# A change to a kernel

A Trainium2 kernel in raw Bass. Each change is traced through the code before it is run; then its result is given, and at the end why.

## The inputs

From the reference program:

~~~python
kernel_name = 'mk_seq_postln_d2_jaxref_r8_551b4a'
~~~

The reference program's inputs, by name, type and shape:

~~~text
L0_attn_x: float32 [4, 1024, 128]
L0_attn_W_dq: float32 [64, 128]
L0_attn_W_uq: float32 [128, 64]
L0_attn_W_dkv: float32 [64, 128]
L0_attn_W_uk: float32 [128, 64]
L0_attn_W_uv: float32 [128, 64]
L0_attn_W_o: float32 [128, 128]
L0_ffn_Wqkv: float32 [6, 128, 3072]
L0_ffn_q_scale: float32 [6, 64]
L0_ffn_k_scale: float32 [6, 64]
L0_ffn_Wo: float32 [6, 1024, 128]
L0_ffn_ln_g: float32 [6, 128]
L0_ffn_ln_b: float32 [6, 128]
L0_ffn_W1: float32 [6, 128, 682]
L0_ffn_b1: float32 [6, 682]
L0_ffn_W2: float32 [6, 341, 128]
L0_ffn_b2: float32 [6, 128]
L1_attn_dw_w: float32 [128, 1, 4]
L1_attn_dw_b: float32 [128]
L1_attn_pw_w: float32 [128, 128]
L1_attn_pw_b: float32 [128]
L1_attn_conv_gamma: float32 [128]
L1_attn_gru_gamma: float32 [128]
L1_attn_ff_gamma: float32 [128]
L1_attn_w_hg: float32 [4, 32, 96]
L1_attn_w_out: float32 [4, 48, 32]
L1_attn_w_gate: float32 [128, 341]
L1_attn_w_value: float32 [128, 341]
L1_attn_w_ff_out: float32 [341, 128]
L1_ffn_wqkv: float32 [2, 128, 1536]
L1_ffn_q_scale: float32 [2, 64]
L1_ffn_k_scale: float32 [2, 64]
L1_ffn_wo: float32 [2, 512, 128]
L1_ffn_ln_g: float32 [2, 128]
L1_ffn_ln_b: float32 [2, 128]
L1_ffn_w1: float32 [2, 128, 682]
L1_ffn_b1: float32 [2, 682]
L1_ffn_w2: float32 [2, 341, 128]
L1_ffn_b2: float32 [2, 128]
~~~

## The kernel

This version passes the check below. Parts that the changes do not touch are left out, as marked.

~~~python
from contextlib import ExitStack
import numpy as np
import concourse.bass as bass
from concourse import mybir
F32 = mybir.dt.float32
BF16 = mybir.dt.bfloat16
ALU = mybir.AluOpType
ACT = mybir.ActivationFunctionType
AX_X = mybir.AxisListType.X
ds = bass.ds
P = 128
SEQS, SEQ = 4, 1024
TOK = SEQS * SEQ
TILES = SEQ // P
HALF = 512
X0 = P
PAD = 3 * P
HD = 64
GH = 8
GW = GH * HD
SCRATCH = 10 * 1024
ARENA = 27 * 1024
LEAD = 4
# ... lines 24 to 26 left out
HC = [114, 114, 113]
HO = [0, 114, 228]
NORM_EPS = 1e-5
MLA_HEADS, MLA_HD, MLA_LAT = 16, 8, 64
DI = 48
# ... lines 32 to 34 left out
ROPE_TILES = TILES + AHEAD
def after(n):
    return n + 1 + LEAD
class Machine:
    def __init__(self, nc, ctx):
        self.nc, self.ctx = nc, ctx
        self.sems = []
        self.settled = self.sem("settled")
        sb = self.sb
        self.xa = sb("xa", [P, X0 + TOK + PAD])
        self.xb = sb("xb", [P, X0 + TOK])
        self.xres = sb("xres", [P, X0 + TOK])
        self.hn = sb("hn", [P, TOK + HALF])
        self.ident = sb("ident", [P, P])
# ... lines 49 to 55 stand in the diff
    def sb(self, name, shape, dt=F32):
        return self.ctx.enter_context(self.nc.sbuf_tensor(name, shape, dt))
    def carve(self, at, shape):
        size = int(np.prod(shape[1:]))
        assert at + size <= ARENA
        ap = self.arena[0:shape[0], at:at + size]
        if len(shape) > 2:
            names = "abcd"[:len(shape) - 1]
            ap = ap.rearrange(f"p ({' '.join(names)}) -> p {' '.join(names)}", **dict(zip(names, shape[1:])))
        return ap, at + size
    def sem(self, name):
        s = self.ctx.enter_context(self.nc.semaphore(name))
        self.sems.append(s)
        return s
    def settle(self, eng):
        eng.sem_inc(self.settled, 1)
    def phase_end(self):
# ... lines 73 to 208 stand in the diff
        self.m = m
        self.w1 = m.sb("ffn_w1", [P, 2 * HID])
        self.w2 = m.sb("ffn_w2", [HC[0], 3, P])
        self.vec = m.sb("ffn_vec", [P, 9])
        self.gate, at = m.carve(0, [HC[0], 3, HALF])
        self.u, at = m.carve(at, [HC[0], 3, HALF])
        self.s_load = m.sem("ffn_loaded")
        self.s_gp = m.sem("ffn_gate_products")
# ... lines 217 to 227 left out
    def phase(self, src, dst, func, sp_work=None, pool_work=None):
        nc, m, s = self.m.nc, self.m, self
        CH = TOK // HALF
        avals, gates, down = m.psum[:, 0:3, :], m.psum[:, 3:6, :], m.psum[:, 6, :]
        off = dict(a=0, g=HID)
        with nc.Block() as block:
            if sp_work:
                block.sync(sp_work)
# ... lines 236 to 238 left out
            def _(pe):
                for x in (s.s_gp, s.s_ap, s.s_down):
                    pe.sem_inc(x, LEAD)
                def up(which, bank, n, at):
                    for c in range(3):
# ... lines 244 to 247 left out
                        nc.tensor.matmul(bank[0:HC[c], c, :], s.w1[:, off[which] + HO[c]:off[which] + HO[c] + HC[c]],
                                         m.hn[:, at], start=True, stop=True, skip_group_check=True).then_inc(s.s_gp if which == "g" else s.s_ap, 1)
# ... lines 250 to 260 left out
            def _(act):
                act.preload_act_table(func)
                act.sem_inc(s.s_gate, LEAD)
                with act.Fori(0, CH) as n:
                    for c in range(3):
                        act.wait_ge(s.s_gp, after(3 * n + c))
                        act.wait_ge(s.s_u, after(3 * (n - 1) + c))
                        nc.scalar.activation(s.gate[0:HC[c], c, :], gates[0:HC[c], c, :], func,
                                             bias=s.vec[0:HC[c], 6 + c:7 + c]).then_inc(s.s_gate, 1)
            @block.vector
            def _(dve):
                dve.sem_inc(s.s_u, LEAD)
                dve.sem_inc(s.s_x, LEAD)
                with dve.Fori(0, CH) as n:
                    for c in range(3):
                        dve.wait_ge(s.s_ap, after(3 * n + c))
                        dve.wait_ge(s.s_gate, after(3 * n + c))
                        dve.wait_ge(s.s_down, after(n - 1))
                        nc.vector.scalar_tensor_tensor(s.u[0:HC[c], c, :], avals[0:HC[c], c, :], s.vec[0:HC[c], 3 + c:4 + c],
                                                       s.gate[0:HC[c], c, :], ALU.add, ALU.mult).then_inc(s.s_u, 1)
                    dve.wait_ge(s.s_down, after(n))
                    here = ds(X0 + n * HALF, HALF)
                    nc.vector.scalar_tensor_tensor(dst[:, here], down, s.vec[:, 2:3], src[:, here],
                                                   ALU.add, ALU.add).then_inc(s.s_x, 1)
        m.phase_end()
class Windowed:
# ... lines 287 to 289 left out
        sb, sem, U = m.sb, m.sem, self.U
# ... lines 291 to 299 left out
        self.h, at = m.carve(0, [P, U, P])
        self.sq, at = m.carve(at, [P, 2 * GW])
        self.ssq = sb("att_ssq", [P, 2 * GH])
        self.lnv = sb("att_lnv", [P, 2 * GH])
        self.y0 = sb("att_y0", [P, 2 * GH])
        self.t1 = sb("att_t1", [P, 2 * GH])
        self.t2 = sb("att_t2", [P, 2 * GH])
        self.t3 = sb("att_t3", [P, 2 * GH])
        self.rinv = sb("att_rinv", [P, 2 * GH])
        self.qkn, at = m.carve(at, [P, 2, GW])
        self.qcos, at = m.carve(at, [P, GW])
        self.qsin, at = m.carve(at, [P, GW])
        self.kcos, at = m.carve(at, [P, GW])
        self.ksin, at = m.carve(at, [P, GW])
        self.qr, at = m.carve(at, [P, GW])
        self.kr, at = m.carve(at, [P, GW])
        self.qt, at = m.carve(at, [P, 4, P])
# ... lines 317 to 320 left out
        self.e, at = m.carve(at, [P, 2, GH, P])
        self.et, at = m.carve(at, [P, GH, P])
        self.den = sb("att_den", [P, GH])
        self.rden = sb("att_rden", [P, GH])
        self.ot, at = m.carve(at, [P, 4, P])
# ... lines 326 to 364 left out
    def load(self, sp, wqkv, wo, scale_qk):
        for dst, src in [(self.wqkv[:, 0:wqkv.shape[-1]], wqkv), (self.wo[:, 0:wo.shape[1], :], wo), (self.scale_qk[:, :, :], scale_qk)]:
            sp.dma_start(dst, src).then_inc(self.s_loaded, 16)
# ... lines 368 to 378 left out
    def phase(self, G, W, sp_work=None):
# ... lines 380 to 390 left out
        def heads(ap, d=HD):
            return ap.rearrange("p (h d) -> p h d", d=d)
# ... lines 393 to 409 left out
        def pe_v(pe, n, k):
# ... lines 411 to 413 left out
            nc.tensor.matmul(p_v, s.h[:, tile % NT, :], s.wqkv[:, at:at + GW], start=True, stop=True, skip_group_check=True).then_inc(s.s_v_projected, 1)
# ... lines 415 to 461 left out
        def act_stage(act, bi, j, k):
# ... lines 463 to 469 left out
            nc.scalar.activation(s.h[64:P, slot, 0:1], m.xa[64:P, ds(col - 1, 1)], ACT.Copy,
                                 scale=s.keep[64:P, tile_of(j, k)]).then_inc(s.s_tile_staged, 1)
        def act_squares(act, n):
            act.wait_ge(s.s_q_k_projected, after(n))
            act.wait_ge(s.s_squares_summed, after(n - 1))
            nc.scalar.activation(s.sq[:, :].rearrange("p (a c) -> p a c", a=2), p_qk, ACT.Square).then_inc(s.s_squared, 1)
        def act_guess(act, n):
            act.wait_ge(s.s_sums_clamped, after(n))
            nc.scalar.activation(s.lnv[:, :], s.ssq[:, :], ACT.Ln, scale=2.0 ** 16).then_inc(s.s_sums_ln, 1)
            act.wait_ge(s.s_sums_ln, after(n))
            act.wait_ge(s.s_norm_inverse, after(n - 1))
            nc.scalar.activation(s.y0[:, :], s.lnv[:, :], ACT.Exp, scale=-0.5, bias=8 * float(np.log(2.0))).then_inc(s.s_norm_guess, 1)
        def act_qk(act, n, k):
# ... lines 483 to 485 left out
            src = p_kt.rearrange("p (c t) -> p c t", c=4)
# ... lines 487 to 517 left out
        def cos_sin(eng, j, k, side, cos_b, sin_b, s_cos, s_sin):
            src = s.qkn[:, side, :]
# ... lines 520 to 691 left out
class Banded:
# ... lines 693 to 699 left out
        sb, sem = m.sb, m.sem
# ... lines 701 to 704 left out
        self.h, at = m.carve(0, [P, self.NT, P])
        self.sq, at = m.carve(at, [P, 2 * GW])
        self.cos, at = m.carve(at, [P, 2, GW])
        self.sin, at = m.carve(at, [P, 2, GW])
        self.qkr, at = m.carve(at, [P, 2, 2, GW])
        self.qt, at = m.carve(at, [P, 4, P])
        self.e, at = m.carve(at, [P, 2, 4, P])
        self.et, at = m.carve(at, [P, 4, P])
        self.ot, at = m.carve(at, [P, 4, P])
        assert at <= SCRATCH
        self.ssq, self.lnv, self.y0, self.t1, self.t2, self.t3, self.rinv = att.ssq, att.lnv, att.y0, att.t1, att.t2, att.t3, att.rinv
# ... lines 716 to 750 left out
    def phase(self, sp_work=None):
# ... lines 752 to 764 left out
        def done(eng, sem, n):
            if n >= 0:
                eng.wait_ge(sem, n + 1)
        def shifted(eng, n):
# ... lines 769 to 791 left out
        def pe_scores(pe, n):
# ... lines 793 to 808 left out
            for c in range(4):
                for b in range(NB):
                    even, odd = (b, b - 1) if b % 2 == 0 else (b - 1, b)
                    at, to = k_place(tile, g, even), k_place(tile, g, odd)
                    step = to - at
# ... lines 814 to 872 left out
        def act_guess(act, n):
            done(act, s.s_sums_clamped, n)
            done(act, s.s_guess, n - 1)
            nc.scalar.activation(s.lnv[:, :], s.ssq[:, :], ACT.Ln, scale=2.0 ** 16).then_inc(s.s_sums_ln, 1)
            done(act, s.s_sums_ln, n)
            done(act, s.s_inverse, n - 1)
            nc.scalar.activation(s.y0[:, :], s.lnv[:, :], ACT.Exp, scale=-0.5, bias=8 * float(np.log(2.0))).then_inc(s.s_guess, 1)
        def act_qk(act, n):
# ... lines 881 to 884 left out
            src = p_kt.rearrange("p (c i s t) -> p c i s t", c=4, i=2, s=2)
# ... lines 886 to 901 left out
        def act_out(act, n):
            done(act, s.s_values_weighted, n)
            done(act, s.s_output_projected, n - 1)
            for p in range(2):
                for odd in range(2):
                    dst = s.ot[HD * p:HD * (p + 1), :, :].rearrange("p c (i o t) -> p c i o t", i=2, o=2)[:, :, :, odd, :]
                    src = ps[HD * odd:HD * (odd + 1), 5 + p, GW // 2:GW].rearrange("p (c i t) -> p c i t", c=4, i=2)
                    ins = nc.scalar.activation(dst, src, ACT.Copy)
            ins.then_inc(s.s_output_copied, 1)
        def dve_rope(dve, n):
# ... lines 912 to 914 left out
            src = p_qk.rearrange("p a (h d) -> p a h d", d=HD)
# ... lines 916 to 918 left out
            to = s.sin[:, :, :].rearrange("p a (h d) -> p a h d", d=HD)
# ... lines 920 to 927 left out
        def dve_maxima(dve, n):
# ... lines 929 to 934 left out
            to = s.e[:, n % 2, :, :].rearrange("p c (b t) -> p b c t", b=2)
# ... lines 936 to 995 left out
            def _(sp):
                if sp_work:
                    sp_work(sp)
                for n in range(UNITS):
                    sp_shift(sp, n)
                shifted(sp, UNITS - 2)
                shifted(sp, UNITS - 1)
            @block.tensor
            def _(pe):
                for i in range(-1, UNITS + 3):
                    unit(pe_qk, pe, i + 1)
                    unit(pe_scores, pe, i - 1)
                    unit(pe_project_out, pe, i - 3)
                    unit(pe_transpose_weights, pe, i - 2)
                    unit(pe_v, pe, i)
                    unit(pe_values, pe, i - 2)
                    unit(pe_transpose, pe, i)
# ... lines 1013 to 1028 left out
            def _(dve):
                for i in range(-1, UNITS + 3):
                    unit(dve_maxima, dve, i - 1)
                    unit(dve_add, dve, i - 3)
                    unit(dve_rope, dve, i + 1)
                    unit(dve_sums, dve, i + 1)
                    unit(dve_weight_sums, dve, i - 1)
            @block.gpsimd
            def _(pool):
                for i in range(-1, UNITS + 2):
                    unit(pool_divide, pool, i - 2)
                    unit(pool_newton, pool, i)
                    unit(pool_normalise, pool, i)
                    unit(pool_rotate, pool, i + 1)
                    unit(pool_clamp, pool, i + 1)
        m.phase_end()
class Mla:
# ... lines 1046 to 1056 left out
        sem = m.sem
        self.qs, at = self.wide(0)
        self.ks, at = self.wide(at)
        self.e, at = m.carve(at, [P, 8, HALF])
        self.oc, at = m.carve(at, [P, 2, HALF])
        self.y, at = m.carve(at, [P, TILES, P])
        self.mx0, at = m.carve(at, [P, 16])
        self.mxp, at = m.carve(at, [P, 2, 16])
        self.mx1, at = m.carve(at, [P, 16])
        self.rden, at = m.carve(at, [P, 4, self.HB])
        stage, at = self.bf(at, 2 * HALF)
# ... lines 1068 to 1074 left out
        self.part, top = self.bf(top, 2 * 3 * HALF)
# ... lines 1076 to 1107 left out
        ap, at = self.bf(at, MLA_HEADS // 2 * SEQ)
# ... lines 1109 to 1115 left out
            def _(sp):
                for name in ("dq", "uqT", "dkv", "uk", "uv", "oT"):
                    sp.dma_start(w[name][:, 0:widths.get(name, P)], t["mla_" + name]).then_inc(s.s_weights_loaded, 16)
            @block.tensor
            def _(pe):
                pe.wait_ge(s.s_weights_loaded, 6 * 16)
                for i, (_, a, b) in enumerate(steps):
                    if i:
                        pe.wait_ge(s.s_weights_copied, i)
                    cols = widths.get(a, P)
                    nc.tensor.matmul(m.psum[0:cols, 0, 0:P], w[a][:, 0:cols], w[b][:, 0:P], start=True, stop=True).then_inc(s.s_weights_multiplied, 1)
            @block.vector
            def _(dve):
                for i, (name, a, _) in enumerate(steps):
                    dve.wait_ge(s.s_weights_multiplied, i + 1)
                    nc.vector.tensor_copy(w[name], m.psum[0:widths.get(a, P), 0, 0:P]).then_inc(s.s_weights_copied, 1)
        m.phase_end()
    def projections(self, scratch):
        nc, m, s = self.m.nc, self.m, self
        scale = float(MLA_HD) ** -0.5
        part = s.part.rearrange("p (a i t) -> p a i t", a=2, i=3)
# ... lines 1137 to 1195 left out
            def _(sp):
                sp.sem_inc(s.s_parts_stored, 16 * LEAD)
                with sp.Fori(0, SEQS) as seq:
                    for half in range(2):
                        n = 2 * seq + half
                        sp.wait_ge(s.s_part3, after(n))
                        m.settle(sp)
                        for a in range(2):
                            sp.dma_start(scratch[a][:, :, ds(seq * SEQ + half * HALF, HALF)].rearrange("i p t -> p i t"),
                                         part[:, a, :, :]).then_inc(s.s_parts_stored, 16)
                sp.wait_ge(s.s_parts_stored, 16 * (4 * SEQS + LEAD))
        m.phase_end()
    def attention(self, scratch):
        nc, m, s = self.m.nc, self.m, self
        HB, U, K, SPAN = self.HB, self.UNITS, len(self.QUADS), TILES // 2
# ... lines 1211 to 1214 left out
            def _(dve):
                nc.vector.memset(s.ks[32:64, :, :], 1.0)
                nc.vector.memset(ps[:, self.WEIGH, :], 0.0)
            @block.gpsimd
            def _(pool):
                nc.gpsimd.memset(s.ks[96:P, :, :], 1.0)
# ... lines 1221 to 1252 left out
        def pair(u, hh):
# ... lines 1254 to 1272 left out
        def maximum_mask(pe, u, k, hh):
# ... lines 1274 to 1276 left out
            if hi == i + 1:
                at, rows = (hi - lo - 1) * P, head_rows(hh, 64)
                nc.tensor.matmul(bank(name)[:, at:at + P], unit[rows, 0, :], mask_q[rows, 0, :], start=False, stop=True, skip_group_check=True)
                nc.tensor.matmul(bank(name)[:, at + 64:at + P], unit[rows, 1, :], mask_q[rows, 1, 64:P], start=False, stop=True,
                                 skip_group_check=True).then_inc(s.s_ring_filled, 1)
        def transpose_maxima(pe, u, sb):
# ... lines 1283 to 1288 left out
            src = s.mx1 if sb else s.mx0
# ... lines 1290 to 1317 left out
        def scores_mask(pe, u, k, hh):
            sb, b = self.QUADS[k]
            if b >= SPAN * sb:
                rows = head_rows(hh, 64)
                nc.tensor.matmul(ps[:, 2 + hh, 0:64], unit[rows, 0, :], mask_k[rows, 0, 0:64], start=False, stop=True, skip_group_check=True)
                nc.tensor.matmul(ps[:, 2 + hh, 0:P], unit[rows, 1, :], mask_k[rows, 1, :], start=False, stop=True,
                                 skip_group_check=True).then_inc(s.s_scores, 1)
# ... lines 1325 to 1350 left out
        def reduce_maximum(dve, u, k, hh):
# ... lines 1352 to 1356 left out
            to = s.mxp[:, piece, at:at + 1] if i >= SPAN else s.mx0[:, at:at + 1]
            nc.vector.reduce_max(to, bank(name)[:, 0:width], AX_X).then_inc(s.s_ring_drained, 1)
# ... lines 1359 to 1363 left out
        def divide(dve, a):
# ... lines 1365 to 1372 left out
            to = s.y[:, SPAN * sb:SPAN * (sb + 1), hb * 32:(hb + 1) * 32].rearrange("p i (h d) -> p i h d", d=MLA_HD)
            nc.vector.tensor_tensor(to, ov[:, :, :, 0:MLA_HD], s.rden[:, :, :].unsqueeze(3).to_broadcast([P, SPAN, HB, MLA_HD]),
                                    ALU.mult).then_inc(s.s_ring_drained, 1)
# ... lines 1376 to 1380 left out
        with nc.Block() as block:
            @block.sync
            def _(sp):
                def load_heads(seq, hb):
                    for dst, a, parts in ((s.qs, 0, s.PART_Q), (s.ks, 1, s.PART_K)):
                        for slot, i in enumerate(parts):
                            for p in range(2):
                                at = 64 * p + slot * MLA_HD
                                heads = scratch[a][i, :, seq * SEQ:(seq + 1) * SEQ].rearrange("(j p d) t -> p d j t", p=2, d=MLA_HD)
                                sp.dma_start(dst[at:at + MLA_HD, 2 * hb:2 * hb + 2, :], heads[p, :, 2 * hb:2 * hb + 2, :]).then_inc(s.s_heads_loaded[hb], 16)
# ... lines 1391 to 1407 left out
            def _(pe):
                pe.sem_inc(s.s_ring_filled, LEAD)
                pe.sem_inc(s.s_scores, LEAD)
                pe.sem_inc(s.s_values_weighted, LEAD)
# ... lines 1412 to 1437 left out
            def _(act):
                act.preload_act_table(ACT.Exp)
                act.sem_inc(s.s_exp, LEAD)
                act.sem_inc(s.s_weighed_copied, LEAD)
                act.sem_inc(s.s_shift_staged, LEAD)
# ... lines 1443 to 1457 left out
            def _(dve):
                dve.sem_inc(s.s_ring_drained, LEAD)
                dve.sem_inc(s.s_maxima_joined, LEAD)
                dve.sem_inc(s.s_reciprocals, LEAD)
# ... lines 1462 to 1478 left out
class Gru:
# ... lines 1480 to 1482 left out
        sb, sem = m.sb, m.sem
# ... lines 1484 to 1486 left out
        self.gain, top = m.carve(top, [P, 4])
# ... lines 1488 to 1491 left out
        self.sg, at = m.carve(0, [R, 2, HALF])
        self.a, at = m.carve(at, [R, 2, HALF])
        self.sh, at = m.carve(at, [R, 2, HALF])
        self.g, at = m.carve(at, [R, 2, HALF])
        self.v, at = m.carve(at, [R, 2, HALF])
        self.h, at = m.carve(at, [R, 2, 2, HALF])
# ... lines 1498 to 1510 left out
    def setup(self, t):
        nc, m, s = self.m.nc, self.m, self
        with nc.Block() as block:
            @block.sync
            def _(sp):
                for dst, name in ((s.pwt, "gru_pwT"), (s.cols[:, 0:9], "gru_cols"), (s.w_hg, "gru_hg"), (s.w_out, "gru_out")):
                    sp.dma_start(dst, t[name]).then_inc(s.s_loaded, 16)
            @block.vector
            def _(dve):
                dve.wait_ge(s.s_loaded, 64)
                for j in range(CONV):
                    nc.vector.tensor_scalar(s.taps[:, j, :], s.pwt[:, :], s.cols[:, j:j + 1], None, ALU.mult)
                nc.vector.tensor_scalar(s.gain[:, 0:3], s.cols[:, 6:9], 1.0, None, ALU.add)
                nc.vector.memset(m.hn[:, TOK:TOK + HALF], 0.0)
                dve.wait_ge(s.s_bias_product, 1)
                nc.vector.tensor_tensor(s.cbias[:, :], m.psum[:, 0, 0:1], s.cols[:, 5:6], ALU.add)
            @block.tensor
            def _(pe):
                pe.wait_ge(s.s_loaded, 64)
                nc.tensor.matmul(m.psum[:, 0, 0:1], s.pwt[:, :], s.cols[:, 4:5], start=True, stop=True).then_inc(s.s_bias_product, 1)
        m.phase_end()
    def conv(self):
        nc, m, s = self.m.nc, self.m, self
        with nc.Block() as block:
            @block.tensor
            def _(pe):
                pe.sem_inc(s.s_convolved, LEAD)
                with pe.Fori(0, SEQS) as seq:
                    for half in range(2):
                        n = 2 * seq + half
                        pe.wait_ge(s.s_added, after(n - 2))
                        for j in range(CONV - 1, -1, -1):
                            lag = CONV - 1 - j
                            at = seq * SEQ + half * HALF - lag
                            cut = lag if half == 0 else 0
                            mm = nc.tensor.matmul(m.psum[:, half, cut:HALF], s.taps[:, j, :], m.hn[:, ds(at + cut, HALF - cut)],
                                                  start=lag == 0, stop=True, skip_group_check=True)
                        mm.then_inc(s.s_convolved, 1)
            @block.vector
            def _(dve):
                dve.sem_inc(s.s_added, LEAD)
                with dve.Fori(0, SEQS) as seq:
                    for half in range(2):
                        n = 2 * seq + half
                        here = ds(X0 + seq * SEQ + half * HALF, HALF)
                        dve.wait_ge(s.s_convolved, after(n))
                        nc.vector.scalar_tensor_tensor(m.xb[:, here], m.psum[:, half, :], s.cbias[:, 0:1], m.xa[:, here],
                                                       ALU.add, ALU.add).then_inc(s.s_added, 1)
        m.phase_end()
    def recurrence(self):
        nc, m, s, R = self.m.nc, self.m, self, self.ROWS
        hid, gate, down = m.psum[0:R, 0:2, :], m.psum[0:R, 2:4, :], m.psum[:, 4:6, :]
        with nc.Block() as block:
            @block.tensor
            def _(pe):
                pe.sem_inc(s.s_gates_projected, LEAD)
                pe.sem_inc(s.s_states_projected, LEAD)
# ... lines 1568 to 1586 left out
            def _(act):
                act.preload_act_table(ACT.Sigmoid)
                for x in (s.s_sigmoid_gate, s.s_coefficients, s.s_sigmoid_hidden):
                    act.sem_inc(x, LEAD)
                with act.Fori(0, SEQS * 2) as n:
                    act.wait_ge(s.s_gates_projected, after(n))
                    act.wait_ge(s.s_hidden_floor, after(n - 1))
                    nc.scalar.activation(s.sh[:, :, :], hid, ACT.Sigmoid).then_inc(s.s_sigmoid_hidden, 1)
                    act.wait_ge(s.s_values, after(n - 1))
                    nc.scalar.activation(s.sg[:, :, :], gate, ACT.Sigmoid).then_inc(s.s_sigmoid_gate, 1)
                    act.wait_ge(s.s_states, after(n - 1))
                    nc.scalar.activation(s.a[:, :, :], gate, ACT.Sigmoid, scale=-1.0).then_inc(s.s_coefficients, 1)
            @block.vector
            def _(dve):
                for x in (s.s_hidden_floor, s.s_hidden_value, s.s_values, s.s_states, s.s_added):
                    dve.sem_inc(x, LEAD)
                def add(n, half):
                    dve.wait_ge(s.s_states_projected, after(n))
                    here = ds(X0 + n * HALF, HALF)
                    nc.vector.tensor_tensor(m.xa[:, here], down[:, half, :], m.xb[:, here], ALU.add).then_inc(s.s_added, 1)
                with dve.Fori(0, SEQS) as seq:
                    for half in range(2):
# ... lines 1609 to 1613 left out
                        nc.vector.scalar_tensor_tensor(s.v[:, :, :], hid, 0.0, s.g[:, :, :], ALU.max, ALU.add).then_inc(s.s_hidden_value, 1)
                        dve.wait_ge(s.s_hidden_value, after(n))
                        dve.wait_ge(s.s_sigmoid_gate, after(n))
                        nc.vector.tensor_tensor(s.g[:, :, :], s.v[:, :, :], s.sg[:, :, :], ALU.mult).then_inc(s.s_values, 1)
# ... lines 1618 to 1620 left out
                        dve.wait_ge(s.s_states, after(n - 1))
                        for c in range(2):
                            ins = nc.vector.tensor_tensor_scan(s.h[:, half, c, :], s.a[:, c, :], s.g[:, c, :],
                                                               0.0 if half == 0 else s.h[:, 0, c, HALF - 1:HALF], ALU.mult, ALU.add)
                        ins.then_inc(s.s_states, 1)
                        add(n, half)
        m.phase_end()
def shape_constants():
    f = np.float32
# ... lines 1630 to 1636 stand in the diff
        W = c["window"]
        lag = i[:, None] - i[None, :]
        own = np.where((lag >= 0) & (lag <= W), 0, MASKED)
        prior = np.full((P, ROPE_TILES, HD), OFF)
        prior[0:W, :, 0:W] = np.where(i[:W, None] <= i[None, :W], 0, MASKED)[:, None, :]
        prior[:, [0, TILES]] = OFF
        if W == 32:
            b, k = i // 32, np.arange(HD)
            own = (k[None, :] // 32) == (b[:, None] % 2)
            after_query, before_window = k[None, :] % 32 > i[:, None] % 32, k[None, :] % 32 < i[:, None] % 32
            prior[:, :, :] = np.where(np.where(own, after_query, before_window), MASKED, 0)[:, None, :]
            prior[0:32, [0, TILES], 32:64] = OFF
# ... lines 1649 to 1652 left out
        t = np.arange(SEQ, dtype=f)
        freqs = t[:, None] * inv_freq[None, :]
        base = ((half + f(0.4 * HD)) / f(1.4 * HD)).astype(f)
        power = ((t - f(SEQ // 2)) / f(W // 2)).astype(f)
        scale = (base[None, :] ** power[:, None]).astype(f)
        cos, sin = np.cos(freqs).astype(f), np.sin(freqs).astype(f)
        tabs = []
        for s in (scale * f(8.0), f(1.0) / scale):
            tabs += [np.concatenate([cos * s, cos * s], 1), np.concatenate([-sin * s, sin * s], 1)]
        tab = np.stack(tabs).astype(f).reshape(4, TILES, P, HD).transpose(2, 0, 1, 3)
        out["rope_" + name] = np.ascontiguousarray(np.concatenate([tab, tab[:, :, 0:AHEAD]], 2))
    keep = np.ones((P, ROPE_TILES), f)
    keep[:, [0, TILES]] = 0
    out["keep"] = keep
    causal = np.where(i[:, None] >= i[None, :], 0, MASKED).astype(f)
    halves = np.stack([a.reshape(2, HD, P) for a in (eye, causal, causal.T)])
# ... lines 1669 to 1671 left out
def ffn_vectors(gain, bias, b2, b1):
    import numpy as np
    L = gain.shape[0]
    v = np.zeros((L, P, 9), np.float32)
    v[:, :, 0], v[:, :, 1], v[:, :, 2] = gain, bias, b2
# ... lines 1677 to 1692 left out
def gru_layout(d):
# ... lines 1694 to 1696 left out
    heads, hd = g["w_hg"].shape[0], g["w_hg"].shape[1]
    hg = np.zeros((P, 4, 2 * DI), np.float32)
    wo = np.zeros((2 * DI, 2, P), np.float32)
    for h in range(heads):
        pair, col = h // 2, (h % 2) * DI
        hg[h * hd:(h + 1) * hd, pair, col:col + DI] = g["w_hg"][h, :, 0:DI]
        hg[h * hd:(h + 1) * hd, 2 + pair, col:col + DI] = g["w_hg"][h, :, DI:]
        wo[col:col + DI, pair, h * hd:(h + 1) * hd] = g["w_out"][h]
    return {"gru_pwT": g["pw_w"].T, "gru_cols": cols, "gru_hg": hg, "gru_out": wo,
            "gru_w1": np.concatenate([g["w_value"], g["w_gate"]], 1), "gru_w2": g["w_ff_out"], "gru_vec": np.zeros((P, 9), np.float32)}
def build(nc, t, out, stages=("mla", "L0", "gru", "L1")):
    with ExitStack() as ctx:
        m = Machine(nc, ctx)
        norm, ffn, att, mla, gru = Norm(m), Ffn(m), Windowed(m), Mla(m), Gru(m)
        band = Banded(m, att)
        loaded = ctx.enter_context(nc.semaphore("loaded"))
        stored = ctx.enter_context(nc.semaphore("stored"))
        scratch = nc.dram_tensor("parts", (2, 3, P, TOK), BF16, kind="Internal").ap()
        halves = m.arena[:, 0:6 * P]
        zeroed = m.sem("zeroed")
        with nc.Block() as block:
# ... lines 1718 to 1734 stand in the diff
                nc.vector.memset(m.xb[:, 0:X0], 0.0)
                nc.vector.tensor_copy(mla.halves[:, :, :, :], halves.rearrange("p (a b c) -> p a b c", a=3, b=2))
        m.phase_end()
        masks = P + ROPE_TILES * HD
        def family_arrays(pre):
            return t[pre + "_wqkv"], t[pre + "_wo"].rearrange("l (c p) n -> l p c n", p=P), t[pre + "_scale_qk"]
        def family_load(pre):
            def load(sp):
# ... lines 1743 to 1747 left out
        def windowed_family(pre):
            c = LOCAL[pre]
            G, L = c["groups"], c["layers"]
            def load(layer):
                return lambda sp: att.load(sp, *(ap[ds(layer, 1)][0] for ap in family_arrays(pre)))
            with nc.Block() as block:
                @block.scalar
                def _(act):
                    nc.scalar.activation(att.mask[:, :], m.hn[:, 0:P], ACT.Copy)
                    nc.scalar.activation(att.mask_p[:, :, :], m.hn[:, P:masks].rearrange("p (t d) -> p t d", d=HD), ACT.Copy)
                @block.vector
                def _(dve):
                    if G == Banded.G:
                        nc.vector.memset(band.kt[:, :], 0.0)
                        nc.vector.memset(band.vt[:, :, :, :, :], 0.0)
                    else:
                        nc.vector.memset(att.kt[:, :, :, :, :], 0.0)
                        nc.vector.memset(att.v[:, :, :, :], 0.0)
                    nc.vector.memset(m.hn[:, TOK:TOK + HALF], 0.0)
                @block.gpsimd
                def _(pool):
                    att.scale_tables(pool)
            m.phase_end()
            with nc.Fori(0, L) as layer:
                load_ffn = lambda sp: ffn.load(sp, *(t[pre + "_" + n][ds(layer, 1)][0] for n in ("w1", "w2", "vec")))
                if G == Banded.G:
                    band.phase(sp_work=load_ffn)
                else:
                    att.phase(G, c["window"], sp_work=load_ffn)
                norm.phase("layer", terms=[(m.center_a, m.xb, False), (m.center_b, m.xb, True)], gain=ffn.vec[:, 0:1],
                           bias=ffn.vec[:, 1:2], out=m.hn)
                ffn.phase(m.xb, m.xa, ACT.Gelu, sp_work=load(layer + 1), pool_work=lambda pool: att.scale_tables(pool, loading=True))
        def outer_norm(sp_work=None):
            norm.phase("layer", terms=[(m.center, m.xres, False), (m.center, m.xa, False)], out=m.xa, out_at=X0, out2=m.xres, sp_work=sp_work)
        if "mla" in stages:
# ... lines 1783 to 1785 left out
            norm.phase("layer", terms=[(m.center, m.xres, False), (m.center, m.xb, False)], out=m.xa, out_at=X0, out2=m.xres,
                       sp_work=family_load("L0"))
# ... lines 1788 to 1798 left out
                def _(sp):
                    ffn.load(sp, t["gru_w1"], t["gru_w2"], t["gru_vec"])
# ... lines 1801 to 1811 left out
        with nc.Block() as block:
            @block.sync
            def _(sp):
                sp.dma_start(out, m.xa[:, X0:X0 + TOK]).then_inc(stored, 16)
                sp.wait_ge(stored, 16)
# ... lines 1817 to 1839 left out
~~~

## The check

Each version is built for the chip and then run in the instruction-level simulator with its race detector on. The run must end, and the outputs must be finite and agree with the reference within bounds. A version can fail by a data race, a semaphore race, a deadlock, NaN or inf, wrong values, a read of memory that it has not written, or a refusal by the build. The simulator fills memory that was never written with NaN and refuses most reads of bytes that still belong to an earlier tile.

## Change 1, to the kernel above

~~~diff
--- before.py
+++ after.py
@@ -49,7 +49,6 @@
         self.center = sb("center", [P, P])
         self.center_a = sb("center_a", [P, P])
         self.center_b = sb("center_b", [P, P])
-        self.mean = sb("mean", [P, P])
         self.ident_bf = sb("ident_bf", [P, P], BF16)
         self.arena = sb("arena", [P, ARENA])
         self.psum = ctx.enter_context(nc.psum_tensor("psum", [P, 8, HALF], F32))
@@ -73,136 +72,158 @@
         nums = sorted(s.num for s in self.sems)
         self.nc.all_engine_barrier(sems_to_clear=range(nums[0], nums[-1] + 1))
 class Norm:
+    CH = TOK // HALF
+    PER = HALF // P
     def __init__(self, m):
         self.m = m
         self.sq, at = m.carve(0, [P, 2, HALF])
-        self.lnv, at = m.carve(at, [P, 2, HALF])
-        self.y0, at = m.carve(at, [P, 2, HALF])
-        self.t1, at = m.carve(at, [P, 2, HALF])
-        self.t2, at = m.carve(at, [P, 2, HALF])
-        self.t3, at = m.carve(at, [P, 2, HALF])
         self.un, at = m.carve(at, [P, 2, HALF])
-        self.fl, at = m.carve(at, [P, 2, HALF])
-        self.s_cen = m.sem("norm_centred")
+        self.edge, at = m.carve(at, [P, SEQS, P])
+        self.ssq, at = m.carve(at, [P, 2, self.PER])
+        self.floored, at = m.carve(at, [P, 2, self.PER])
+        self.lnv, at = m.carve(at, [P, 2, self.PER])
+        self.y0, at = m.carve(at, [P, 2, self.PER])
+        self.t1, at = m.carve(at, [P, 2, self.PER])
+        self.t2, at = m.carve(at, [P, 2, self.PER])
+        self.t3, at = m.carve(at, [P, 2, self.PER])
+        self.s_edge = m.sem("norm_edges")
+        self.s_turned = m.sem("norm_turned")
         self.s_sq = m.sem("norm_squared")
-        self.s_var = m.sem("norm_variance")
-        self.s_floor = m.sem("norm_floored")
+        self.s_sums = m.sem("norm_sums")
+        self.s_floored = m.sem("norm_floored")
         self.s_ln = m.sem("norm_ln")
         self.s_y0 = m.sem("norm_guess")
         self.s_t1 = m.sem("norm_newton1")
         self.s_t2 = m.sem("norm_newton2")
         self.s_t3 = m.sem("norm_newton3")
         self.s_un = m.sem("norm_scaled")
+        self.s_back = m.sem("norm_turned_back")
         self.s_out = m.sem("norm_written")
+        self.s_copied = m.sem("norm_copied")
     def phase(self, kind, terms=None, src=None, gain=None, bias=None, out=None, out_at=0, out2=None, sp_work=None):
         nc, m, s = self.m.nc, self.m, self
+        CH, PER = self.CH, self.PER
         layer = kind == "layer"
-        ln_scale = 2.0 ** 24
-        floor = 1e-24 / P
-        eps = NORM_EPS if layer else 0.0
-        CH = TOK // HALF
-        pairs = [(n, n + 1) for n in range(0, CH, 2)]
-        def cen(n):
+        edges = layer and any(shifted for _, _, shifted in terms)
+        scale = 2.0 ** 17
+        eps = P * NORM_EPS if layer else 0.0
+        floor = 1e-24
+        def turned(n):
             return m.psum[:, n % 4, :]
-        def var(n):
+        def back(n):
             return m.psum[:, 4 + n % 4, :]
+        def heads(ap):
+            return ap.rearrange("p (t d) -> p t d", t=PER)
         def chunk(buf, n, at=X0):
             return buf[:, at + n * HALF:at + (n + 1) * HALF]
+        def done(eng, sem, n):
+            if n >= 0:
+                eng.wait_ge(sem, n + 1)
+        def pe_turn(pe, n):
+            done(pe, s.s_un, n - 4)
+            for i in range(PER):
+                tile = PER * n + i
+                seq, at = tile // TILES, X0 + tile * P
+                to = turned(n)[:, i * P:(i + 1) * P]
+                if not layer:
+                    mm = nc.tensor.transpose(to, src[:, at:at + P], m.ident[:, :])
+                    continue
+                for k, (mat, buf, shifted) in enumerate(terms):
+                    tokens = buf[:, at - shifted:at - shifted + P]
+                    if shifted and seq and tile % TILES == 0:
+                        pe.wait_ge(s.s_edge, SEQS)
+                        tokens = s.edge[:, seq, :]
+                    mm = nc.tensor.matmul(to, tokens, mat[:, :], start=k == 0, stop=True, skip_group_check=True)
+            mm.then_inc(s.s_turned, 1)
+        def pe_back(pe, n):
+            done(pe, s.s_un, n)
+            done(pe, s.s_out, n - 4)
+            for i in range(PER):
+                mm = nc.tensor.transpose(back(n)[:, i * P:(i + 1) * P], s.un[:, n % 2, i * P:(i + 1) * P], m.ident[:, :])
+            mm.then_inc(s.s_back, 1)
+        def act_square(act, n):
+            done(act, s.s_turned, n)
+            done(act, s.s_sums, n - 2)
+            nc.scalar.activation(s.sq[:, n % 2, :], turned(n), ACT.Square).then_inc(s.s_sq, 1)
+        def act_guess(act, n):
+            done(act, s.s_sums if layer else s.s_floored, n)
+            done(act, s.s_y0, n - 2)
+            nc.scalar.activation(s.lnv[:, n % 2, :], (s.ssq if layer else s.floored)[:, n % 2, :], ACT.Ln, scale=scale,
+                                 bias=eps * scale).then_inc(s.s_ln, 1)
+            done(act, s.s_ln, n)
+            done(act, s.s_t3, n - 2)
+            nc.scalar.activation(s.y0[:, n % 2, :], s.lnv[:, n % 2, :], ACT.Exp, scale=-0.5, bias=12 * float(np.log(2.0))).then_inc(s.s_y0, 1)
+        def act_write(act, n):
+            done(act, s.s_back, n)
+            if gain is not None:
+                nc.scalar.activation(chunk(out, n, out_at), back(n), ACT.Identity, scale=gain,
+                                     bias=bias if bias is not None else 0.0).then_inc(s.s_out, 1)
+            else:
+                nc.scalar.activation(chunk(out, n, out_at), back(n), ACT.Copy).then_inc(s.s_out, 1)
+        def dve_sum(dve, n):
+            done(dve, s.s_sq, n)
+            done(dve, s.s_ln, n - 2)
+            done(dve, s.s_t1, n - 2)
+            nc.vector.reduce_sum(s.ssq[:, n % 2, :], heads(s.sq[:, n % 2, :]), AX_X).then_inc(s.s_sums, 1)
+            if not layer:
+                done(dve, s.s_sums, n)
+                nc.vector.tensor_scalar(s.floored[:, n % 2, :], s.ssq[:, n % 2, :], floor, None, ALU.max).then_inc(s.s_floored, 1)
+        def dve_newton(dve, n):
+            done(dve, s.s_y0, n)
+            done(dve, s.s_t2, n - 2)
+            nc.vector.scalar_tensor_tensor(s.t1[:, n % 2, :], s.ssq[:, n % 2, :], eps if layer else floor, s.y0[:, n % 2, :],
+                                           ALU.add if layer else ALU.max, ALU.mult).then_inc(s.s_t1, 1)
+            done(dve, s.s_t1, n)
+            done(dve, s.s_t3, n - 2)
+            nc.vector.scalar_tensor_tensor(s.t2[:, n % 2, :], s.t1[:, n % 2, :], -0.5 / P, s.y0[:, n % 2, :], ALU.mult, ALU.mult).then_inc(s.s_t2, 1)
+            done(dve, s.s_t2, n)
+            done(dve, s.s_un, n - 2)
+            nc.vector.scalar_tensor_tensor(s.t3[:, n % 2, :], s.t2[:, n % 2, :], 1.5, s.y0[:, n % 2, :], ALU.add, ALU.mult).then_inc(s.s_t3, 1)
+        def dve_scale(dve, n):
+            done(dve, s.s_t3, n)
+            done(dve, s.s_back, n - 2)
+            nc.vector.tensor_tensor(heads(s.un[:, n % 2, :]), heads(turned(n)), s.t3[:, n % 2, :].unsqueeze(2).to_broadcast([P, PER, P]),
+                                    ALU.mult).then_inc(s.s_un, 1)
+        def step(part, eng, n):
+            if 0 <= n < CH:
+                part(eng, n)
         with nc.Block() as block:
-            if sp_work:
-                block.sync(sp_work)
+            if sp_work or out2 is not None:
+                @block.sync
+                def _(sp):
+                    if sp_work:
+                        sp_work(sp)
+                    if out2 is not None:
+                        for n in range(CH):
+                            done(sp, s.s_out, n)
+                            sp.dma_start(chunk(out2, n, out_at), chunk(out, n, out_at)).then_inc(s.s_copied, 16)
+                        sp.wait_ge(s.s_copied, 16 * CH)
             @block.tensor
             def _(pe):
-                pe.sem_inc(s.s_cen, LEAD)
-                pe.sem_inc(s.s_var, LEAD)
-                for pair in pairs:
-                    for n in pair:
-                        if not layer:
-                            break
-                        pe.wait_ge(s.s_un, after(n - 4))
-                        for i, (mat, buf, shifted) in enumerate(terms):
-                            cut = 1 if shifted and n % 2 == 0 else 0
-                            at = X0 + n * HALF + cut - shifted
-                            mm = nc.tensor.matmul(cen(n)[:, cut:HALF], mat[:, :], buf[:, at:at + HALF - cut], start=i == 0, stop=True,
-                                                  skip_group_check=True)
-                        mm.then_inc(s.s_cen, 1)
-                    for n in pair:
-                        pe.wait_ge(s.s_sq, after(n))
-                        pe.wait_ge(s.s_t1, after(n - 4))
-                        nc.tensor.matmul(var(n), m.mean[:, :], s.sq[:, n % 2, :], start=True, stop=True, skip_group_check=True).then_inc(s.s_var, 1)
+                for n in range(-3, CH):
+                    step(pe_turn, pe, n + 3)
+                    step(pe_back, pe, n)
             @block.scalar
             def _(act):
                 act.preload_act_table_set("natural_log_exp_and_others")
-                for x in (s.s_sq, s.s_ln, s.s_y0, s.s_out):
-                    act.sem_inc(x, LEAD)
-                def finish(n):
-                    act.wait_ge(s.s_un, after(n))
-                    if gain is not None:
-                        nc.scalar.activation(chunk(out, n, out_at), s.un[:, n % 2, :], ACT.Identity, scale=gain,
-                                             bias=bias if bias is not None else 0.0).then_inc(s.s_out, 1)
-                    else:
-                        nc.scalar.activation(chunk(out, n, out_at), s.un[:, n % 2, :], ACT.Copy).then_inc(s.s_out, 1)
-                for pair in pairs:
-                    for n in pair:
-                        act.wait_ge(s.s_var, after(n - 2))
-                        if layer:
-                            act.wait_ge(s.s_cen, after(n))
-                        nc.scalar.activation(s.sq[:, n % 2, :], cen(n) if layer else chunk(src, n), ACT.Square).then_inc(s.s_sq, 1)
-                    for n in pair:
-                        if n >= 2:
-                            finish(n - 2)
-                    for n in pair:
-                        act.wait_ge(s.s_var if layer else s.s_floor, after(n))
-                        act.wait_ge(s.s_y0, after(n - 2))
-                        nc.scalar.activation(s.lnv[:, n % 2, :], var(n) if layer else s.fl[:, n % 2, :], ACT.Ln, scale=ln_scale,
-                                             bias=eps * ln_scale).then_inc(s.s_ln, 1)
-                    for n in pair:
-                        act.wait_ge(s.s_ln, after(n))
-                        act.wait_ge(s.s_t3, after(n - 2))
-                        nc.scalar.activation(s.y0[:, n % 2, :], s.lnv[:, n % 2, :], ACT.Exp, scale=-0.5,
-                                             bias=12 * float(np.log(2.0))).then_inc(s.s_y0, 1)
-                for n in pairs[-1]:
-                    finish(n)
+                for n in range(-2, CH + 1):
+                    step(act_guess, act, n + 1)
+                    step(act_square, act, n + 2)
+                    step(act_write, act, n - 1)
             @block.vector
             def _(dve):
-                for x in (s.s_floor, s.s_t1, s.s_t2, s.s_t3, s.s_un):
-                    dve.sem_inc(x, LEAD)
-                def floored(pair):
-                    for n in pair:
-                        dve.wait_ge(s.s_var, after(n))
-                        dve.wait_ge(s.s_ln, after(n - 2))
-                        nc.vector.tensor_scalar(s.fl[:, n % 2, :], var(n), floor, None, ALU.max).then_inc(s.s_floor, 1)
-                if not layer:
-                    floored(pairs[0])
-                for i, pair in enumerate(pairs):
-                    for n in pair:
-                        dve.wait_ge(s.s_y0, after(n))
-                        dve.wait_ge(s.s_t2, after(n - 2))
-                        nc.vector.scalar_tensor_tensor(s.t1[:, n % 2, :], var(n), eps if layer else floor, s.y0[:, n % 2, :],
-                                                       ALU.add if layer else ALU.max, ALU.mult).then_inc(s.s_t1, 1)
-                    if not layer and i + 1 < len(pairs):
-                        floored(pairs[i + 1])
-                    for n in pair:
-                        dve.wait_ge(s.s_t1, after(n))
-                        dve.wait_ge(s.s_t3, after(n - 2))
-                        nc.vector.scalar_tensor_tensor(s.t2[:, n % 2, :], s.t1[:, n % 2, :], -0.5, s.y0[:, n % 2, :],
-                                                       ALU.mult, ALU.mult).then_inc(s.s_t2, 1)
-                    for n in pair:
-                        dve.wait_ge(s.s_t2, after(n))
-                        dve.wait_ge(s.s_un, after(n - 2))
-                        nc.vector.scalar_tensor_tensor(s.t3[:, n % 2, :], s.t2[:, n % 2, :], 1.5, s.y0[:, n % 2, :],
-                                                       ALU.add, ALU.mult).then_inc(s.s_t3, 1)
-                    for n in pair:
-                        dve.wait_ge(s.s_t3, after(n))
-                        dve.wait_ge(s.s_out, after(n - 2))
-                        nc.vector.tensor_tensor(s.un[:, n % 2, :], cen(n) if layer else chunk(src, n), s.t3[:, n % 2, :],
-                                                ALU.mult).then_inc(s.s_un, 1)
-            if out2 is not None:
+                for n in range(-1, CH):
+                    step(dve_newton, dve, n)
+                    step(dve_sum, dve, n + 1)
+                    step(dve_scale, dve, n)
+            if edges:
                 @block.gpsimd
                 def _(pool):
-                    for n in range(CH):
-                        pool.wait_ge(s.s_out, after(n))
-                        nc.gpsimd.tensor_copy(chunk(out2, n, out_at), chunk(out, n, out_at))
+                    buf = [buf for _, buf, shifted in terms if shifted][0]
+                    nc.gpsimd.memset(s.edge[:, :, 0:1], 0.0).then_inc(s.s_edge, 1)
+                    for seq in range(1, SEQS):
+                        at = X0 + seq * SEQ
+                        nc.gpsimd.tensor_copy(s.edge[:, seq, 1:P], buf[:, at:at + P - 1]).then_inc(s.s_edge, 1)
         m.phase_end()
 class Ffn:
     def __init__(self, m):
@@ -1630,7 +1651,7 @@
     eye = np.eye(P, dtype=f)
     center = eye - f(1.0 / P)
     upper = (np.arange(P) >= HD)[:, None]
-    parts = [eye, center, np.where(upper, f(0), center), np.where(upper, center, f(0)), np.full((P, P), 1.0 / P, f)]
+    parts = [eye, center, np.where(upper, f(0), center), np.where(upper, center, f(0))]
     out = {"squares": np.concatenate(parts, 1).astype(f)}
     i = np.arange(P)
     for name, c in LOCAL.items():
@@ -1718,17 +1739,17 @@
             @block.sync
             def _(sp):
                 n = 0
-                for dst, src in [(m.ident, 0), (m.center, 1), (m.center_a, 2), (m.center_b, 3), (m.mean, 4)]:
+                for dst, src in [(m.ident, 0), (m.center, 1), (m.center_a, 2), (m.center_b, 3)]:
                     sp.dma_start(dst[:, :], t["squares"][:, src * P:(src + 1) * P]).then_inc(loaded, 16)
                 sp.dma_start(att.keep[:, :], t["keep"]).then_inc(loaded, 16)
                 sp.dma_start(halves, t["halves"]).then_inc(loaded, 16)
                 sp.dma_start(m.xa[:, X0:X0 + TOK], t["xT"]).then_inc(loaded, 16)
                 sp.dma_start(m.xres[:, X0:X0 + TOK], t["xT"]).then_inc(loaded, 16)
-                sp.wait_ge(loaded, 9 * 16)
+                sp.wait_ge(loaded, 8 * 16)
             @block.vector
             def _(dve):
                 nc.vector.memset(m.hn[:, :], 1.0)
-                dve.wait_ge(loaded, 9 * 16)
+                dve.wait_ge(loaded, 8 * 16)
                 nc.vector.tensor_copy(m.ident_bf[:, :], m.ident[:, :])
                 nc.vector.memset(m.xa[:, 0:X0], 0.0)
                 nc.vector.memset(m.xa[:, X0 + TOK:X0 + TOK + PAD], 0.0)
~~~

### Trace

1. Hunks in order.
   - `m.mean` is dropped.
   - `Norm.__init__` carves `sq`, `un`, `edge` and seven `[P,2,4]` statistics, and has 14 semaphores instead of 11.
   - `phase` is rewritten: banks 0-3 hold token-major data (`turned`), and banks 4-7 hold the transposed-back data (`back`).
   - Waits change from `after` with LEAD to `done` with plain counts.
   - `out2` moves from a Pool copy to SP DMAs on `s_copied`.
   - Pool now builds `edge`.
   - `squares` shrinks from five to four matrices, and the `loaded` total goes from 9 to 8.

2. Constants and load. There are four squares plus `keep`, `halves`, `xa` and `xres`, so 8 DMAs and 8*16 = 128. Both waits ask for 128. No printed line after the change reads `m.mean`; left-out lines cannot be checked. The arena use is 1024 + 1024 + 512 + 7*8 = 2616 columns, against 8192 before, so nothing kept above it is newly touched.

3. Algebra of the first matmul. The old form was `mat` stationary and `buf` moving, giving out[f,t] = sum_k mat[k,f] buf[k,t]. The new form has `tokens` stationary and `mat` moving, giving out[t,f] = sum_k buf[k,t] mat[k,f]. That is the exact transpose, also for the asymmetric `center_a` and `center_b`. Each output is 128 columns inside one bank.

4. Do the four groups per bank harm each other's bits? For n=0, i=0: k=0 starts and clears the bank, then k=1 accumulates on columns 0-127. Then i=1 starts and clears all bits of the bank again. The Trainium skill's PSUM page says such a clear drops bits and not data, and group 0 has already received its last matmul. No later matmul adds to it, so the values survive.

5. Scaling. The sum is P times the mean, with P = 2^7. Ln takes sum * 2^17 = mean * 2^24. The bias `eps * scale` = 128e-5 * 2^17 = 1e-5 * 2^24, the same constant as before. Exp adds 12 ln 2 after -0.5, giving mean^-0.5. Newton: t1 = (ssq + eps)*y0, t2 = t1 * (-0.5/P) * y0, t3 = (t2 + 1.5)*y0. The 1/P sits where the mean was. For the other kind, `floor` 1e-24 on the sum equals 1e-24/P on the mean. The formula agrees.

6. PSUM reuse. `pe_turn(4)` writes bank 0 after `done(pe, s.s_un, 0)`. Readers of bank 0 for n=0 are the square and the scale. The scale follows t3, y0, ln, sums and sq, so both have ended. `pe_back(4)` writes bank 4 after `s_out` reaches 1, and `act_write(0)` was its only reader. ACT and DVE both read `turned(n)`, but through the same chain never at once.

7. SBUF slots, n=2 over n=0.
   - `sq` waits `s_sums` 1, the reader.
   - `ssq` waits `s_ln` and `s_t1`, both readers; in the floored kind `s_ln` also comes after the floored read.
   - `lnv` waits `s_y0`.
   - `y0` waits `s_t3`, the last of three in-order readers.
   - `t1` waits `s_t2`, `t2` waits `s_t3`, and `t3` waits `s_un`.
   - `un` waits `s_back`, whose increment sits on the last of four transposes; matmuls complete in program order.

   The same-engine reads after writes t1 to t2 and t3 to un each have a `done` on their producer, and ssq to t1 is ordered through ACT by the `done` on `s_y0`. No slot is left open.

8. Could the orders deadlock?
   - PE: turn0, turn1, turn2, then turn3/back0, turn4/back1, and so on.
   - ACT: square0; guess0, square1; guess1, square2; guess2, square3, write0.
   - DVE: sum0; newton0, sum1, scale0; newton1, sum2, scale1.

   guess0 needs sum0, which needs square0. newton0 needs guess0. sum1 needs square1, and ACT issues that right after guess0. scale2 needs back0, which needs scale0. Middle trip: square5 needs turn5, which needs scale1, while ACT stands at guess4, which needs sum4, which needs square4; all are earlier work. Last trip: PE does back7 after scale7, and ACT at n=8 does write7. Every chain points backwards.

9. Edges. Pool increments `s_edge` once for the memset and three times for the copies: 4 = SEQS. PE waits for 4 at tiles 8, 16 and 24, so every increment is needed and no subset can satisfy it. Column 0 is zero, and columns 1..127 of seq 1 are `buf[:, X0+1024 : X0+1024+127]`, the tokens shifted by one. Memset and copies write disjoint columns. `edge[:,0,1:]` stays unwritten, but `seq` nonzero is required to read. All operands are SBUF, legal for GpSimd.

10. What of sequence 0? Tile 0 reads `buf[:, X0-1 : X0+127]`, so column 127 of `xb` is newly read, where the old `cut` skipped it. The printed writer is `memset(m.xb[:, 0:X0], 0.0)` before the first `phase_end`, giving the required zero. Can something overwrite it? FFN writes `dst` (`xa`) from X0 upward, conv writes `xb` from X0, and the MLA and attention writers of `xb` are left out. A pipelined windowed loop writing a nonzero dummy tile into that pad would put a finite wrong term on token 0. The printed lines show no such write.

11. `out2`. SP waits `s_out` n+1, then copies the `xa` chunk to `xres`. PE's reads of that `xres` chunk ended before `s_turned` n, which precedes `s_out` n. `pe_turn(n+3)` reads other columns, and these terms are unshifted. The eight DMAs share one semaphore, but the single wait is for the full 128, so partial completions cannot fool it. `sp_work` runs first and waits on nothing printed from this phase; the family load body is left out.

12. Legality. The fp32 transpose writes fp32 PSUM. `dve_scale` has one PSUM input and one broadcast SBUF input. `reduce_sum` takes `[P,4,128]` to `[P,4]` in fp32. `at - shifted` with a boolean is an integer. The three more semaphores stand against the 256 on the core, of which some are reserved; the printed list does not show the total.

13. Weighing. Ordering, arithmetic and progress hold on the printed lines. The riskiest new access is column `X0-1` of `xb` for tile 0, closed by the startup memset unless an unseen attention store puts a nonzero value in the pad, which would appear as wrong values. The forecast is that the version passes.

Verdict before the run: it passes the check (chance of passing: 77 in 100).

### Result

The version passed the check. It also gave the right result on a Trainium2 chip.

## Why change 1 passed

A near version deadlocked:

~~~text
DeadlockException: Deadlock detected!
simulate(): machine quiescent with 10 timeline(s) still parked — deadlock:
  The program has branches, so an instruction said to be still to come may never run.
  Core 0: DVE is stuck at I-65 (TensorCopy, kernel.py:1753): loaded (Sem236) is 128 and must be >= 144. Everything found on this core that adds to it has run; SP I-59 (DMACopy, kernel.py:1747) is the last in program order.
  Core 0: SP is stuck at I-70 (UnconditionalBranch, just after kernel.py:1747): loaded (Sem236) is 128 and must be >= 144. Everything found on this core that adds to it has run; SP I-59 (DMACopy, kernel.py:1747) is the last in program order.
[cut]
~~~

From that version to this one:

~~~diff
--- before.py
+++ after.py
@@ -1652,5 +1652,5 @@
     center = eye - f(1.0 / P)
     upper = (np.arange(P) >= HD)[:, None]
-    parts = [eye, center, np.where(upper, f(0), center), np.where(upper, center, f(0)), np.full((P, P), 1.0 / P, f)]
+    parts = [eye, center, np.where(upper, f(0), center), np.where(upper, center, f(0))]
     out = {"squares": np.concatenate(parts, 1).astype(f)}
     i = np.arange(P)
@@ -1746,9 +1746,9 @@
                 sp.dma_start(m.xa[:, X0:X0 + TOK], t["xT"]).then_inc(loaded, 16)
                 sp.dma_start(m.xres[:, X0:X0 + TOK], t["xT"]).then_inc(loaded, 16)
-                sp.wait_ge(loaded, 9 * 16)
+                sp.wait_ge(loaded, 8 * 16)
             @block.vector
             def _(dve):
                 nc.vector.memset(m.hn[:, :], 1.0)
-                dve.wait_ge(loaded, 9 * 16)
+                dve.wait_ge(loaded, 8 * 16)
                 nc.vector.tensor_copy(m.ident_bf[:, :], m.ident[:, :])
                 nc.vector.memset(m.xa[:, 0:X0], 0.0)
~~~

The printed code holds because every producer and wait was renumbered together. The easiest place to break is the start-up block. Removing `(m.mean, 4)` leaves four squares DMAs, plus `keep`, `halves`, `xa` and `xres`: eight DMAs, each `then_inc(loaded, 16)`, so `loaded` can reach 8*16 = 128. Both waits now read `8 * 16`.

The near version kept `9 * 16` = 144 in both. Its message says exactly this: DVE and SP are stuck because `loaded` "is 128 and must be >= 144", and everything that adds to it has run. It also still built the fifth matrix in `parts`; the message blames only the count. The rule comes from the message and the code: a wait above the sum of all increments never ends. The DMA page's completion count of 16 gives the same total.

Inside `Norm`, each two-slot buffer is guarded by a wait on its last reader, such as `done(dve, s.s_back, n - 2)` before `un` is rewritten. Each bank reused after four chunks is guarded too: `done(pe, s.s_un, n - 4)` and `done(pe, s.s_out, n - 4)`. In the L0 family, the new read of column `X0-1` for sequence 0 meets the zero from `nc.vector.memset(m.xb[:, 0:X0], 0.0)`. No run shows the version without those guards.

The trace in hindsight. The forecast was right. Step 2 decided it against the near version: it counted eight DMAs, 8*16 = 128, and matched both waits. Steps 6, 7 and 8 close the bank, slot and order risks; recounted, their trips hold.



Step 10 left open whether an unprinted attention store could overwrite the `xb` pad; the pass and the correct chip result settle that no harmful value reached the output. Step 11 left out the family load body, and step 12 the total number of semaphores; the build and both runs settle those as well. Step 2 could not see every possible reader of `m.mean`, and none stopped the run.

To carry over. When a change removes a DMA that increments a shared semaphore, recount all its increments and compare the total with every wait on it, on each engine.
